# A change to a kernel

A Trainium2 kernel in raw Bass. Each change is traced through the code before it is run; then its result is given, and at the end why.

## The inputs

From the reference program:

~~~python
kernel_name = 'mk_seq_postln_d2_jaxref_r8_4bdee6'
~~~

The reference program's inputs, by name, type and shape:

~~~text
L0_attn_x: float32 [8, 256, 256]
L0_attn_Wq: float32 [16, 128, 256]
L0_attn_Wk: float32 [16, 128, 256]
L0_attn_Wv: float32 [16, 128, 256]
L0_ffn_router_w: float32 [256, 16]
L0_ffn_router_b: float32 [16]
L0_ffn_expert_w: float32 [256, 256]
L0_ffn_expert_b: float32 [256]
L1_attn_W: float32 [512, 256]
L1_attn_b: float32 [512]
L1_ffn_rms_weight: float32 [256]
L1_ffn_router_w: float32 [256, 8]
L1_ffn_w_gate: float32 [8, 256, 128]
L1_ffn_w_up: float32 [8, 256, 128]
L1_ffn_w_down: float32 [8, 128, 256]
L1_ffn_sw_gate: float32 [256, 128]
L1_ffn_sw_up: float32 [256, 128]
L1_ffn_sw_down: float32 [128, 256]
~~~

## The kernel

This version passes the check below. Parts that the changes do not touch are left out, as marked.

~~~python
from contextlib import ExitStack
import concourse.bass as bass
from concourse import mybir
F32 = mybir.dt.float32
BF16 = mybir.dt.bfloat16
I32 = mybir.dt.int32
F32R = mybir.dt.float32r
ACT = mybir.ActivationFunctionType
ALU = mybir.AluOpType
AX = mybir.AxisListType
P = 128
NB, T, C = 8, 256, 256
TT = T // P
NT = NB * TT
HC = 128
NH, HD = 16, 8
# ... lines 17 to 27 left out
LG_SLOT = 6
OT_SLOTS = (6, 7)
# ... lines 30 to 39 stand in the diff
LAG = 3
VW = 32
NEG = -1.0e30
SCALE = float(HD) ** -0.5
LN_EPS = 1e-5
E0 = 16
# ... lines 46 to 52 stand in the diff
Q = 4
QT = NT // Q
QN = QT * P
# ... lines 56 to 62 stand in the diff
        def keep(name, shape, dt=F32):
# ... lines 64 to 104 stand in the diff
            return ctx.enter_context(nc.psum_tensor(name, shape, dt))
        def sem(name):
            return ctx.enter_context(nc.semaphore(name))
        def at_least(eng, s, n):
            if n > 0:
                eng.wait_ge(s, n)
        w_nat = sb("w_nat", [P, 3, P])
# ... lines 112 to 120 stand in the diff
        kT = sb("kT", [P, 2, PAIRS, T], BF16)
        qT = sb("qT", [P, 2, 2, PAIRS, T], BF16)
# ... lines 123 to 135 left out
        rb0 = sb("rb0", [P, E0])
# ... lines 137 to 142 stand in the diff
        obank = psum("obank", [P, 512])
        ld_w = sem("ld_w")
        ld_x = [sem(f"ld_x{b}") for b in range(NB)]
# ... lines 146 to 149 left out
        fill_ps, k_sb, q_sb = sem("fill_ps"), sem("k_sb"), sem("q_sb")
# ... lines 151 to 157 left out
        o_div, added, filled = sem("o_div"), sem("added"), sem("filled")
# ... lines 159 to 182 stand in the diff
            return u, c, c % 2, [4 * u + j for j in js]
        def fill_view(b, f):
            return misc[fills[f] % 2][:, :].bitcast(BF16).rearrange("p (a r t) -> p a r t", a=2, r=2)
        block = ctx.enter_context(nc.Block())
        @block.sync
        def _(sp):
            sp.dma_start(x[:, 0:TT, :], x_in[0].rearrange("(n p) c -> p n c", p=P)).then_inc(ld_x[0], 16)
            for i, w in enumerate((Wq, Wk, Wv)):
                sp.dma_start(w_nat[:, i, :], w[:, 0:HD, 0:HC]).then_inc(ld_w, 16)
            sp.dma_start(r0w[:, :, :], r0_w.rearrange("(k p) e -> p k e", p=P)).then_inc(ld_w, 16)
            sp.dma_start(rb0[:, :], r0_b.partition_broadcast(P)).then_inc(ld_w, 16)
            for b in range(1, NB):
                sp.dma_start(x[:, TT * b:TT * (b + 1), :],
                             x_in[b].rearrange("(n p) c -> p n c", p=P)).then_inc(ld_x[b], 16)
            later = [(m.e0w[:, :, :], e0_w.rearrange("(k p) c -> p k c", p=P)), (m.e0b[:, :], e0_b.partition_broadcast(P)),
# ... lines 198 to 223 stand in the diff
            pool.memset(ident[:, :], 0.0).then_inc(pool_c, 1)
            pool.memset(ident_b[:, :], 0.0).then_inc(pool_c, 1)
            pool.memset(causal[:, :, :], 0.0).then_inc(pool_c, 1)
            pool.memset(half_neg[:, :], -0.5).then_inc(pool_c, 1)
# ... lines 228 to 237 left out
            for par in range(2):
                other = slice(64 - 64 * par, P - 64 * par)
                pool.wait_ge(*((v_fixed, 2) if par == 0 else (q_zero, 1)))
# ... lines 241 to 260 stand in the diff
                pool.affine_select(out=m.same[:, 0, :], in_=m.same[:, 0, :], compare_op=ALU.not_equal, fill=1.0,
                                   base=-E0 * c, pattern=[[-1, E0]], channel_multiplier=1).then_inc(masks, 1)
            pool.wait_ge(masks, NB + 1)
            pool.tensor_copy(m.same[:, 1:, :], m.same[:, 0:1, :].to_broadcast([P, NB - 1, E0])).then_inc(masks, 1)
# ... lines 265 to 270 stand in the diff
                part = probs[:, u, lo:hi, :].rearrange("p c (h t) -> p (c h) t", t=w)[:, :, 0:P]
                pool.affine_select(out=part, in_=part, compare_op=ALU.is_ge, fill=0.0, base=0,
                                   pattern=[[0, 8], [1, P]], channel_multiplier=-1).then_inc(b_cut, 1)
            def add_attn(b):
                for t in range(TT):
                    pool.wait_ge(o_div, TT * b + t + 1)
                    xv = x[:, TT * b + t, 0:HC].rearrange("p (r a d) -> p a r d", a=2, d=HD)
                    pool.tensor_tensor(xv, xv, attn[:, t, :, :, :], ALU.add).then_inc(added, 1)
            def scales(b):
                pool.wait_ge(ln_mv, b + 1)
                at_least(pool, ln_x, TT * b)
# ... lines 282 to 298 stand in the diff
                    cut(s - 2, 1, 2, 6)
# ... lines 300 to 302 left out
                if prev:
# ... lines 304 to 321 stand in the diff
            act.wait_ge(wT_ps, 1)
            act.copy(wT[:, :], misc[0][:, 0:3 * P]).then_inc(wT_sb, 1)
            def nmT_out(b):
                act.wait_ge(nmT_ps, b + 1)
                at_least(act, nm_rows, 32 * b)
                act.copy(nmT[:, :], misc[NMT % 2][:, :].bitcast(BF16)[0:48, 0:T]).then_inc(nmT_sb, 1)
            def inT_out(b):
                act.wait_ge(inT_ps, b + 1)
                act.copy(in_T[:, b % 2, :], misc[INT % 2][:, 0:T]).then_inc(inT_sb, 1)
# ... lines 331 to 344 left out
            def exps(b, k):
# ... lines 346 to 350 left out
                act.activation(probs[:, u, k % 6, :], bbank[n % 3][:, :], ACT.Exp, scale=SCALE).then_inc(b_exp, 1)
            def o_out(b, u):
                act.wait_ge(pv_ps, 2 * b + u + 1)
                if u == 0:
                    at_least(act, ot_ps, TT * (b - 1))
# ... lines 356 to 371 stand in the diff
                    act.wait_ge(b_ps, 12 * (b - 2) + 6 * (f // 2) + 6)
                act.copy(kT[:, b % 2, 2 * f:2 * f + 2, :], fill_view(b, f)[:, 1]).then_inc(k_sb, 1)
            def normalise(b):
                act.wait_ge(ln_rs, 2 * b + 2)
                for t in range(TT):
                    xv = x[:, TT * b + t, :]
                    act.activation(xv, xv, ACT.Identity, bias=shift[:, t:t + 1], scale=rstd[:, t:t + 1]
                                   ).then_inc(ln_x, 1)
# ... lines 380 to 389 stand in the diff
                        qkv_out(s + 1, k - 1)
                    if k in (3, 4) and has(FILL2):
# ... lines 392 to 400 stand in the diff
                        inT_out(s + 2)
# ... lines 402 to 413 stand in the diff
                        o_out(s - 2, 1)
                    if k == 11 and has(NMT):
# ... lines 416 to 419 left out
        def _(dve):
            ticks = [0]
            def tick(ins):
                ticks[0] += 1
                ins.then_inc(dve_c, 1)
                return ticks[0]
# ... lines 426 to 463 left out
            def qk_parts(b, t):
                stack = stacks[:, b % 2]
                q, k = stack[:, 0, t, :, :], stack[:, 1, t, :, :]
                first = stack[:, :, t, :, 0:HD]
# ... lines 468 to 481 left out
            def fill_out(b, f):
# ... lines 483 to 485 left out
                for par in range(2):
                    rows = slice(64 * par, 64 * par + 64)
# ... lines 488 to 533 left out
                def has(n):
                    return uses(s)[n]
# ... lines 536 to 557 left out
        def _(pe):
# ... lines 559 to 582 left out
            def scores_b(b, k):
# ... lines 584 to 590 left out
                for j, pair in enumerate(pairs):
                    mm = pe.matmul(bank[:, j * w:(j + 1) * w], kT[:, b % 2, pair, s0:s0 + P],
                                   qT[:, b % 2, par, pair, t0:T], start=True, stop=True)
                mm.then_inc(b_ps, 1)
            def values(b, u, par):
# ... lines 596 to 603 left out
                for j in range(4):
                    h = 8 * u + 2 * j + par
                    mm = pe.matmul(obank[32 * j:32 * j + 32, par * T + P:(par + 1) * T], vaug[:, b % VB, 1, h, :],
# ... lines 607 to 609 left out
            def free_bank(s, n):
                if (s, n) in ((-2, INT), (-1, QKV1)):
                    return pe.wait_ge(wT_sb, 1)
                a, m = max((a, m) for a in (s - 1, s) for m in range(n % 2, MISC, 2) if uses(a)[m] and (a, m) < (s, n))
                read, per_sequence, nth = emptied[m]
                pe.wait_ge(read, per_sequence * (a + ahead[m]) + nth)
            def nm_rows_T(b):
                free_bank(b - ahead[NMT], NMT)
                pe.wait_ge(nm_tok, b + 1)
                for t in range(TT):
                    mm = pe.transpose(misc[NMT % 2][:, :].bitcast(BF16)[0:48, t * P:(t + 1) * P],
                                      nm[:, t, :, :, :].rearrange("p a i r -> p (a i r)"), ident_b[:, :])
                mm.then_inc(nmT_ps, 1)
            def o_T(b, t):
# ... lines 624 to 626 left out
                for par in range(2):
                    for u in range(2):
                        g = par * 2 + u
                        mm = pe.transpose(misc[(OT0 + t) % 2][:, g * P:(g + 1) * P],
                                          oT[:, b % 2, u, par, t * P:(t + 1) * P], ident[:, :])
                mm.then_inc(ot_ps, 1)
            def in_tr(b):
                free_bank(b - ahead[INT], INT)
                pe.wait_ge(ld_x[b], 16)
                for t in range(TT):
                    mm = pe.transpose(misc[INT % 2][:, t * P:(t + 1) * P], x[:, TT * b + t, 0:HC], ident[:, :])
# ... lines 638 to 643 left out
            def fill(b, f):
# ... lines 645 to 647 left out
                for a in range(2):
                    for r in range(2):
                        for t in range(TT):
                            pair = 2 * f + r
                            mm = pe.transpose(view[:, a, r, t, :],
                                              stacks[:, b % 2, a, t, 2 * pair:2 * pair + 2, :].rearrange("p h d -> p (h d)"),
                                              ident_b[:, :])
                mm.then_inc(fill_ps, 1)
            def x_T(b):
                free_bank(b - ahead[XT], XT)
                pe.wait_ge(ln_x, TT * (b + 1))
                for k in range(2):
                    for t in range(TT):
                        mm = pe.transpose(misc[XT % 2][:, (k * TT + t) * P:(k * TT + t + 1) * P],
                                          x[:, TT * b + t, k * P:(k + 1) * P], ident[:, :])
                mm.then_inc(xT_ps, 1)
            def logits(b):
                free_bank(b - ahead[LG], LG)
                pe.wait_ge(xT_sb, b + 1)
# ... lines 667 to 683 stand in the diff
                for k in range(12):
                    if 0 <= s < NB:
# ... lines 686 to 692 left out
                    if k == XT_SLOT and has(XT):
                        x_T(s - 3)
                    if k == LG_SLOT and has(LG):
# ... lines 696 to 704 stand in the diff
                        in_tr(s + 2)
                    b, kb = (s - 2, k + 12 - LAG) if k < LAG else (s - 1, k - LAG)
                    if 0 <= b < NB:
                        scores_b(b, kb)
                    if k in V1_SLOTS and has(OT0):
                        values(s - 2, 1, k - V1_SLOTS[0])
                    if k in (10, 11) and has(NMT):
# ... lines 712 to 718 stand in the diff
            return ctx.enter_context(nc.psum_tensor(name, shape, dt))
        def sem(name):
            return ctx.enter_context(nc.semaphore(name))
# ... lines 722 to 728 stand in the diff
        nth = sb("nth", [P, 2, P])
# ... lines 730 to 733 left out
        junk = sb("junk", [P, 2 * P], BF16)
        above = sb("above", [P, 2, 2 * P], BF16)
        thr = sb("thr", [P, 2, 4])
        pre = sb("pre", [P, 4])
# ... lines 738 to 755 stand in the diff
        hT_hi = sb("hT_hi", [P, Q, 2, QN])
        hT_lo = sb("hT_lo", [P, Q, 2, QN])
        bst = sb("bst2", [P, NT, 6])
# ... lines 759 to 774 left out
        tr = [psum(f"tr{i}", [P, 512]) for i in range(2)]
# ... lines 776 to 783 stand in the diff
        ln_mv = [sem(f"ln{i}_mv") for i in range(3)]
# ... lines 785 to 794 left out
        dve_c, act_c = sem("dve_c2"), sem("act_c2")
# ... lines 796 to 805 stand in the diff
        for t in range(FIRST_EXPERT + Q * EX + 2):
            stages = [(t - b, q) for q, b in enumerate(BEGIN) if 0 <= t - b < STAGES]
# ... lines 808 to 834 left out
        def normalise(eng, i, q, tiles):
            eng.wait_ge(ln_rs[i], 2 * (q + 1))
            for n in tiles:
                n += QT * q
                if eng is nc.scalar:
                    w = nc.scalar.activation(x[:, n, :], x[:, n, :], ACT.Identity, bias=shift[:, n:n + 1],
                                             scale=rstd[:, n:n + 1])
# ... lines 842 to 849 left out
        def _(sp):
# ... lines 851 to 855 left out
            sp.wait_ge(stored, 16 * NB)
        @block.gpsimd
        def _(pool):
            pool.wait_ge(lower_ok, 1)
            pool.tensor_scalar(frac[:, :], lower[:, :], 2.0 ** -LOW, -0.5, ALU.mult, ALU.add).then_inc(frac_ok, 1)
            for k in range(2):
# ... lines 862 to 867 stand in the diff
                if i > 0:
                    normed(pool, i - 1, q)
                pool.tensor_tensor(rstd[:, n0:n1], mv[:, n0:n1, 1], half_neg[:, 0:QT], ALU.pow
                                   ).then_inc(ln_rs[i], 1)
                pool.wait_ge(ln_rs[i], 2 * q + 1)
                pool.tensor_tensor(shift[:, n0:n1], mv[:, n0:n1, 0], rstd[:, n0:n1], ALU.mult).then_inc(ln_rs[i], 1)
            def sigmoid(q, k):
                pool.wait_ge(z_sb, 4 * q + 2 * k + 1)
                gv = gate[:, q, k, :]
                pool.tensor_scalar(gv, gv, 0.5, 0.5, ALU.mult, ALU.add).then_inc(g_ok, 1)
            def over_rms(q):
                n0, n1 = QT * q, QT * (q + 1)
                pool.wait_ge(ms_ok, q + 1)
                pool.tensor_tensor(rr[:, n0:n1], ss[:, n0:n1], half_neg[:, 0:QT], ALU.pow).then_inc(rr_ok, 1)
# ... lines 882 to 890 left out
            def expert(i, side):
                if i < Q * EX:
                    pool.wait_ge(hi_ok, i + 1)
                    at_least(pool, dn_ps, 2 * (i - 1))
                    for h in range(2):
                        at = slice(h * QN // 2, (h + 1) * QN // 2)
                        pool.tensor_tensor(act_lo[:, i % 2, at].bitcast(F32R), act_in[:, i % 2, at], act_hi[:, i % 2, at],
                                           ALU.subtract).then_inc(lo_ok, 1)
# ... lines 899 to 903 left out
        def _(act):
            def count(r):
                act.wait_ge(cand_ok, r)
                if r == 0:
                    act.wait_ge(pr_sb, 1)
                if r == FIRST_LOW:
# ... lines 910 to 916 stand in the diff
            act.copy(prob[:, :, :], tr[0][:, 0:2 * P].rearrange("p (j t) -> p j t", j=2)).then_inc(prob_ok, 1)
            for k in range(2):
                act.wait_ge(w1_ps, k + 1)
                act.copy(w1T_hi[:, k, :].bitcast(F32R), mm[k][:, :]).then_inc(w1_sb, 1)
# ... lines 921 to 928 stand in the diff
                    act.wait_ge(x2_ps, 2 * q + k + 1)
                    at_least(act, z_ps, 4 * (q - 1))
                    act.copy(x2_hi[:, q % 2, k, :].bitcast(F32R), tr[k][:, :]).then_inc(x2_sb, 1)
            def squash(q, k):
                act.wait_ge(z_ps, 4 * q + 2 * k + 1)
                act.activation(gate[:, q, k, :], zb[0][:, :], ACT.Tanh, bias=b1h[:, k:k + 1],
                               scale=0.5).then_inc(z_sb, 1)
                act.wait_ge(z_ps, 4 * q + 2 * k + 2)
                act.activation(val[:, q, k, :], zb[1][:, :], ACT.Tanh,
                               bias=m.b1[:, 2 + k:3 + k]).then_inc(z_sb, 1)
            def squares(q):
                normed(act, 1, q)
                for n in range(QT * q, QT * (q + 1)):
                    at_least(act, sq_ok, n)
                    act.activation(sq[:, :], x[:, n, :], ACT.Square, accum_out=ss[:, n:n + 1]).then_inc(sq_ok, 1)
            def hT_out(q):
                for k in range(2):
                    act.wait_ge(xr_ps, 2 * q + k + 1)
                    act.activation(hT_hi[:, q, k, :].bitcast(F32R), tr[k][:, :], ACT.Copy,
                                   scale=m.rms[:, k:k + 1]).then_inc(hT_ok, 1)
# ... lines 949 to 965 left out
            def expert(i, side):
                if 0 < i <= Q * EX:
# ... lines 968 to 970 left out
                    act.copy(act_hi[:, j % 2, :].bitcast(F32R), act_in[:, j % 2, :]).then_inc(hi_ok, 1)
                if i < Q * EX:
                    act.wait_ge(gu_ps, 2 * i + 1)
                    at_least(act, act_ok, i - 1)
                    act.activation(half[:, i % 2, :], gb[:, :], ACT.Tanh, scale=0.5).then_inc(sil_ok, 1)
# ... lines 976 to 980 left out
        def _(dve):
            ticks = [0]
            def tick(ins):
# ... lines 984 to 991 stand in the diff
            dve.wait_ge(pr_sb, 1)
            for r in range(ROUNDS):
                now, then = thresholds(r), thr[:, (r + 1) % 2, :]
                at_least(dve, cand_ok, r)
                if r == FIRST_LOW:
                    dve.wait_ge(frac_ok, 1)
                    dve.scalar_tensor_tensor(fine[:, :], upper[:, :], thr[:, r % 2, 0:1], frac[:, :], ALU.subtract,
                                             ALU.add).then_inc(fine_ok, 1)
                    dve.wait_ge(fine_ok, 1)
                values = upper if r < FIRST_LOW else fine
                for j in range(2):
                    w = dve.tensor_scalar(above[:, j, :], values[:, :], now[:, 1 + j:2 + j], None, ALU.is_ge, ALU.add,
                                          accum_out=cnt[:, j:j + 1])
# ... lines 1005 to 1018 stand in the diff
            dve.wait_ge(prob_ok, 1)
            dve.tensor_scalar(over[:, :, :].rearrange("p j t -> p (j t)"), fine[:, :], cand[:, :], None, ALU.is_gt,
# ... lines 1021 to 1025 left out
            dve.wait_ge(counted, ROUNDS + 1)
            for j in range(2):
                v = tick(dve.tensor_tensor_scan(nth[:, j, :], m.ones[:, :], tie[:, j, :], 0.0, ALU.mult, ALU.add))
            dve.wait_ge(totals, ROUNDS + 1)
            v = tick(dve.tensor_copy(tot[:, :], tr[1][:, 8:13]))
            dve.wait_ge(dve_c, v)
# ... lines 1032 to 1043 left out
            dve.tensor_tensor(over[:, :, :], over[:, :, :], prob[:, :, :], ALU.mult).then_inc(chosen, 1)
# ... lines 1045 to 1049 left out
            def statistics(i, q):
# ... lines 1051 to 1053 left out
                dve.wait_ge(dve_c, v)
                for n in range(n0, n1):
                    v = tick(dve.bn_aggr(mv[:, n, :], bst[:, n, :]))
                dve.wait_ge(dve_c, v)
# ... lines 1058 to 1067 stand in the diff
                    dve.wait_ge(g_ok, 2 * q + k + 1)
# ... lines 1069 to 1167 left out
            def add_down(i):
# ... lines 1169 to 1171 left out
                for t in range(QT):
# ... lines 1173 to 1178 left out
                    share = 0.5 if e == 0 else w1[:, n, e - 1:e]
# ... lines 1180 to 1194 left out
        def _(pe):
# ... lines 1196 to 1199 left out
            for k in range(2):
# ... lines 1201 to 1214 stand in the diff
            pe.wait_ge(chosen, 1)
# ... lines 1216 to 1231 left out
                return w
            def linear(q, k):
# ... lines 1234 to 1239 stand in the diff
                        at = slice(d * P, (d + 1) * P)
# ... lines 1241 to 1253 left out
            def h_T(q):
                pe.wait_ge(xr_ok, QT * (q + 1))
                for k in range(2):
                    tr_free(pe, TURN1, q, k)
                    for t in range(QT):
                        w = pe.transpose(tr[k][:, t * P:(t + 1) * P], xr[:, t, k * P:(k + 1) * P], ident[:, :])
# ... lines 1260 to 1265 stand in the diff
                        at = slice(t * P, (t + 1) * P)
# ... lines 1267 to 1275 stand in the diff
                    hidden_T(q)
# ... lines 1277 to 1280 left out
            def gate_up(i):
# ... lines 1282 to 1287 stand in the diff
                        w = three_passes(bank[:, :], (w_hi[:, j, e, k, :], w_lo[:, j, e, k, :]),
                                         (hT_hi[:, q, k, :], hT_lo[:, q, k, :]), k == 0, k == 1)
                    w.then_inc(gu_ps, 1)
            def down(i):
# ... lines 1292 to 1327 left out
~~~

## The check

Each version is built for the chip and then run in the instruction-level simulator with its race detector on. The run must end, and the outputs must be finite and agree with the reference within bounds. A version can fail by a data race, a semaphore race, a deadlock, NaN or inf, wrong values, a read of memory that it has not written, or a refusal by the build. The simulator fills memory that was never written with NaN and refuses most reads of bytes that still belong to an earlier tile.

## Change 1, to the kernel above

~~~diff
--- before.py
+++ after.py
@@ -30,10 +30,6 @@
 SOFT_SLOT = 7
 RES_SLOTS = (7, 8)
 SOFTB_SLOT = 9
-Y_SLOT = 8
-SPLIT_SLOTS = (6, 7, 8)
-ROWS = 27
-N_LATER = 6
 FILL_SLOTS = (9, 10)
 Q_LATE = 1
 VB = 4
@@ -46,7 +42,9 @@
 TOP = NB * T // E0
 BITS, LOW = 30, 14
 ROUNDS, FIRST_LOW = BITS // 2, (BITS - LOW) // 2
-N_TABLES = 6 + 2 * (ROUNDS + 1) + 4
+N_TABLES = 9 + 2 * (ROUNDS + 1) + 3 + 2
+HIGH_FROM = 2
+N_LATER = 12
 E1, TOP1 = 8, 2
 FF = 128
 RMS_EPS = 1e-6
@@ -56,7 +54,8 @@
 ON_DVE = 3
 BEGIN = (0, 1, 3, 5)
 FIRST_EXPERT = 13
-MISC = 14
+MISC = 12
+HELD = 3 * 3 * QT
 def program(nc, x_in, Wq, Wk, Wv, r0_w, r0_b, e0_w, e0_b, W1, b1, rms_w, r1_w, w_gate, w_up, w_down,
             sw_gate, sw_up, sw_down, out):
     with ExitStack() as whole:
@@ -64,41 +63,38 @@
             return whole.enter_context(nc.sbuf_tensor(name, shape, dt))
         m = Kept()
         m.x = keep("x", [P, NT, C])
-        m.y0 = keep("y0", [P, NT, C])
+        m.xT = keep("xT", [P, 2, NB * T])
         m.sg = keep("sg", [P, NT, E0])
         m.ident = keep("ident", [P, P])
         m.half_neg = keep("half_neg", [P, NT])
         m.same = keep("same", [P, NB, E0], BF16)
         m.before = keep("before", [P, NB, E0], BF16)
         m.ones = keep("ones", [P, P])
-        m.step = keep("step", [P, ROUNDS + 1, 4])
-        m.sign = keep("sign", [P, 4])
+        m.e0w = keep("e0w", [P, 2, C])
+        m.e0b = keep("e0b", [P, C])
+        m.e0b_3 = keep("e0b_3", [P, C], BF16)
+        m.share = keep("share", [P, P], BF16)
+        m.gain = keep("gain", [P, ROUNDS + 1, 3])
         m.fan = keep("fan", [P, 4])
         m.fans = keep("fans", [P, ROUNDS + 1, 4])
         m.first = keep("first", [P, 2, 4])
-        m.e0w = keep("e0w", [P, 2, C])
-        m.e0b = keep("e0b", [P, C])
+        m.short = keep("short", [P, 3], BF16)
         m.w1_nat = keep("w1_nat", [P, 4, C])
         m.b1 = keep("b1s", [P, 4])
         m.rms = keep("rms", [P, 2])
         m.r1w = keep("r1w", [P, 2, E1])
-        m.r1_hi = keep("r1_hi", [P, 2, E1])
-        m.r1_lo = keep("r1_lo", [P, 2, E1])
-        m.w_lo = keep("w_lo", [P, 3, E1 + 1, 2, FF])
-        m.w_hi = keep("w_hi", [P, 3, E1 + 1, 2, FF])
-        attention(nc, m, x_in, Wq, Wk, Wv, r0_w, r0_b, e0_w, e0_b, W1, b1, rms_w, r1_w, w_gate, w_up, w_down,
-                  sw_gate, sw_up, sw_down)
+        with nc.sbuf_tensor("w", [P, 3, E1 + 1, 2, FF], F32) as m.w:
+            attention(nc, m, x_in, Wq, Wk, Wv, r0_w, r0_b, e0_w, e0_b, W1, b1, rms_w, r1_w, w_gate, w_up, w_down,
+                      sw_gate, sw_up, sw_down)
         rest_of_layers(nc, m, out)
+class Kept:
+    pass
 def quantum(r):
     return 2.0 ** (BITS - LOW - 2 - 2 * r)
-def weight_row(weights, r):
-    return weights[:, r % 3, r // 3].rearrange("p k f -> p (k f)")
-class Kept:
-    pass
 def attention(nc, m, x_in, Wq, Wk, Wv, r0_w, r0_b, e0_w, e0_b, W1, b1, rms_w, r1_w, w_gate, w_up, w_down,
               sw_gate, sw_up, sw_down):
     with ExitStack() as ctx:
-        x, sg, ident, half_neg, y0 = m.x, m.sg, m.ident, m.half_neg, m.y0
+        x, xT, sg, ident, half_neg = m.x, m.xT, m.sg, m.ident, m.half_neg
         def sb(name, shape, dt=F32):
             return ctx.enter_context(nc.sbuf_tensor(name, shape, dt))
         def psum(name, shape, dt=F32):
@@ -112,9 +108,7 @@
         wT = sb("wT", [P, 3 * P])
         ident_b = sb("ident_b", [P, P], BF16)
         causal = sb("causal", [P, 4, P], BF16)
-        w_in = sb("w_in", [P, 2, 3, 2, FF])
         in_T = sb("in_T", [P, 2, T])
-        xT = sb("xT", [P, 2, 2, T])
         stacks = sb("stacks", [P, 2, 2, TT, NH, 64], BF16)
         rest = sb("rest", [P, TT, 2 * P])
         rest_b = sb("rest_b", [P, TT, 2 * P], BF16)
@@ -137,6 +131,10 @@
         r0w = sb("r0w", [P, 2, E0])
         lg = sb("lg", [P, TT, E0])
         lgm = sb("lgm", [P, TT])
+        e0b_hi = sb("e0b_hi", [P, C], BF16)
+        e0b_mid = sb("e0b_mid", [P, C], BF16)
+        e0b_low = sb("e0b_low", [P, C], BF16)
+        e0b_rest = sb("e0b_rest", [P, C])
         misc = [psum(f"misc{i}", [P, 512]) for i in range(2)]
         abank = [psum(f"abank{i}", [P, 512]) for i in range(2)]
         bbank = [psum(f"bbank{i}", [P, 512]) for i in range(3)]
@@ -159,24 +157,17 @@
         v_fixed, q_zero = sem("v_fixed"), sem("q_zero")
         dve_c, act_c, pool_c = sem("dve_c"), sem("act_c"), sem("pool_c")
         ld_later, masks = sem("ld_later"), sem("masks")
-        ld_e = [sem(f"ld_e{e}") for e in range(E1 + 1)]
-        tables = sem("tables")
-        y0_ps, y0_sb, y0_ok = sem("y0_ps"), sem("y0_sb"), sem("y0_ok")
-        whi_ok, wlo_ok, r1_ok = sem("whi_ok"), sem("wlo_ok"), sem("r1_ok")
+        tables, bias_ok = sem("tables"), sem("bias_ok")
         def uses(s):
             return [0 <= s + ahead[n] < NB for n in range(MISC)]
-        NMT, QKV0, QKV1, FILL2, FILL3, XT, LG, OT0, OT1, Y0, Y1, FILL0, FILL1, INT = range(MISC)
-        ahead = {NMT: -1, QKV0: 1, QKV1: 1, FILL2: 0, FILL3: 0, XT: -3, LG: -3, OT0: -2, OT1: -2, Y0: -3, Y1: -3,
-                 FILL0: 1, FILL1: 1, INT: 2}
+        NMT, QKV0, QKV1, FILL2, FILL3, XT, LG, OT0, OT1, FILL0, FILL1, INT = range(MISC)
+        ahead = {NMT: -1, QKV0: 1, QKV1: 1, FILL2: 0, FILL3: 0, XT: -3, LG: -3, OT0: -2, OT1: -2, FILL0: 1,
+                 FILL1: 1, INT: 2}
         fills = [FILL0, FILL1, FILL2, FILL3]
         emptied = {NMT: (nmT_sb, 1, 1), OT0: (o_div, 2, 1), OT1: (o_div, 2, 2), INT: (inT_sb, 1, 1),
                    QKV0: (part_r, 2, 1), QKV1: (part_r, 2, 2), XT: (xT_sb, 1, 1),
                    LG: (lg_in, 1, 1), FILL0: (q_sb, 8, 2), FILL1: (q_sb, 8, 4),
-                   FILL2: (q_sb, 8, 6), FILL3: (q_sb, 8, 8), Y0: (y0_sb, 2, 1), Y1: (y0_sb, 2, 2)}
-        def raw_row(r):
-            return w_in[:, r // 3 % 2, r % 3].rearrange("p k f -> p (k f)")
-        def rows_of(s):
-            return range(max(3 * s - 3, 0), max(min(3 * s, ROWS), 0))
+                   FILL2: (q_sb, 8, 6), FILL3: (q_sb, 8, 8)}
         def chunk(k):
             u, c = divmod(k, 6)
             js = range(4) if c < 2 else (range(0, 2) if c < 4 else range(2, 4))
@@ -198,26 +189,21 @@
                      (m.w1_nat[:, :, :], W1.rearrange("(n p) c -> p n c", p=P)),
                      (m.b1[:, :], b1.rearrange("(n p) -> p n", p=P)),
                      (m.rms[:, :], rms_w.rearrange("(k p) -> p k", p=P)),
-                     (m.r1w[:, :, :], r1_w.rearrange("(k p) e -> p k e", p=P))]
+                     (m.r1w[:, :, :], r1_w.rearrange("(k p) e -> p k e", p=P)),
+                     (m.w[:, 0, 0], sw_gate.rearrange("(k p) f -> p k f", p=P)),
+                     (m.w[:, 1, 0], sw_up.rearrange("(k p) f -> p k f", p=P)), (m.w[:, 2, 0], sw_down.rearrange("f (k d) -> f k d", k=2)),
+                     (m.w[:, 0, 1:], w_gate.rearrange("e (k p) f -> p e k f", p=P)),
+                     (m.w[:, 1, 1:], w_up.rearrange("e (k p) f -> p e k f", p=P)),
+                     (m.w[:, 2, 1:], w_down.rearrange("e f (k d) -> f e k d", k=2))]
             for dst, src in later:
                 sp.dma_start(dst, src, allow_slow_non_contiguous=True).then_inc(ld_later, 16)
-            def expert_in(e):
-                if e >= 2:
-                    sp.wait_ge(wlo_ok, 3 * (e - 1))
-                gate, up, down = (sw_gate, sw_up, sw_down) if e == 0 else (w_gate[e - 1], w_up[e - 1], w_down[e - 1])
-                sp.dma_start(w_in[:, e % 2, 0], gate.rearrange("(k p) f -> p k f", p=P)).then_inc(ld_e[e], 16)
-                sp.dma_start(w_in[:, e % 2, 1], up.rearrange("(k p) f -> p k f", p=P)).then_inc(ld_e[e], 16)
-                sp.dma_start(w_in[:, e % 2, 2], down.rearrange("f (k d) -> f k d", k=2)).then_inc(ld_e[e], 16)
-            expert_in(0)
             for b in range(NB):
                 sp.wait_ge(nmT_sb, b + 1)
                 for par in range(2):
                     sp.dma_start(qT[64 * par + KS:64 * par + KM, b % 2, par, :, :],
                                  nmT[24 * par:24 * par + 24, :]
                                  ).then_inc(nm_rows, 16)
-                expert_in(b + 1)
             sp.wait_ge(ld_later, 16 * N_LATER)
-            sp.wait_ge(ld_e[E1], 48)
         N_LDW = 16 * (3 + 2)
         @block.gpsimd
         def _(pool):
@@ -241,20 +227,6 @@
                 pool.memset(qT[other, :, par, :, :].bitcast(F32), 0.0).then_inc(q_zero, 1)
             pool.wait_ge(q_zero, 2)
             pool.memset(m.ones[:, :], 1.0).then_inc(pool_c, 1)
-            pool.memset(m.sign[:, 0:3], 1.0).then_inc(tables, 1)
-            pool.memset(m.sign[:, 3:4], -1.0).then_inc(tables, 1)
-            for j in range(4):
-                pool.memset(m.fan[:, j:j + 1], -3.0 if j == 3 else float(j)).then_inc(tables, 1)
-            pool.wait_ge(tables, 6)
-            for r in range(ROUNDS + 1):
-                pool.tensor_scalar(m.step[:, r, :], m.sign[:, :], quantum(r), None, ALU.mult).then_inc(tables, 1)
-                pool.tensor_scalar(m.fans[:, r, :], m.fan[:, :], quantum(r), None, ALU.mult).then_inc(tables, 1)
-            for i, unit in enumerate((1.0, 2.0 ** -LOW)):
-                pool.tensor_scalar(m.first[:, i, :], m.sign[:, :], -0.5 * unit, None, ALU.mult).then_inc(tables, 1)
-            pool.wait_ge(tables, N_TABLES - 2)
-            for i in range(2):
-                pool.tensor_tensor(m.first[:, i, :], m.first[:, i, :], m.fans[:, i * FIRST_LOW, :], ALU.add
-                                   ).then_inc(tables, 1)
             pool.memset(m.same[:, 0, :], 0.0).then_inc(masks, 1)
             for c in range(NB):
                 pool.wait_ge(masks, c + 1)
@@ -265,6 +237,33 @@
             pool.wait_ge(masks, NB + 2)
             pool.affine_select(out=m.before[:, :, :], in_=m.same[:, :, :], compare_op=ALU.is_gt, fill=0.0, base=0,
                                pattern=[[E0, NB], [0, E0]], channel_multiplier=-1).then_inc(masks, 1)
+            pool.memset(m.share[:, :], 1.0 / 32).then_inc(tables, 1)
+            pool.memset(m.short[:, 0:2], -(TOP - 1) / 8.0).then_inc(tables, 1)
+            pool.memset(m.short[:, 2:3], -(NB * T - 2.0 * TOP) / 8.0).then_inc(tables, 1)
+            for j in range(4):
+                pool.memset(m.fan[:, j:j + 1], float(j)).then_inc(tables, 1)
+            pool.memset(m.gain[:, 0, 0:2], quantum(0)).then_inc(tables, 1)
+            pool.memset(m.gain[:, 0, 2:3], -quantum(0)).then_inc(tables, 1)
+            pool.wait_ge(tables, 9)
+            for r in range(ROUNDS + 1):
+                pool.tensor_scalar(m.fans[:, r, :], m.fan[:, :], quantum(r), quantum(r - 1) if r > 0 else 0.0, ALU.mult,
+                                   ALU.add).then_inc(tables, 1)
+                if r > 0:
+                    pool.tensor_scalar(m.gain[:, r, :], m.gain[:, 0, :], quantum(r) / quantum(0), None, ALU.mult
+                                       ).then_inc(tables, 1)
+            for i, unit in enumerate((1.0, 2.0 ** -LOW)):
+                pool.tensor_scalar(m.first[:, i, :], m.fan[:, :], quantum(i * FIRST_LOW), -0.5 * unit, ALU.mult, ALU.add
+                                   ).then_inc(tables, 1)
+            def bias_parts():
+                pool.wait_ge(ld_later, 16 * N_LATER)
+                pool.memset(m.e0b_3[:, :], 0.0).then_inc(bias_ok, 1)
+                pool.tensor_copy(e0b_hi[:, :], m.e0b[:, :]).then_inc(bias_ok, 1)
+                pool.wait_ge(bias_ok, 2)
+                pool.tensor_tensor(e0b_rest[:, :], m.e0b[:, :], e0b_hi[:, :], ALU.subtract).then_inc(bias_ok, 1)
+                pool.wait_ge(bias_ok, 3)
+                pool.tensor_copy(e0b_mid[:, :], e0b_rest[:, :]).then_inc(bias_ok, 1)
+                pool.wait_ge(bias_ok, 4)
+                pool.tensor_tensor(e0b_low[:, :], e0b_rest[:, :], e0b_mid[:, :], ALU.subtract).then_inc(bias_ok, 1)
             def cut(b, u, lo, hi):
                 pool.wait_ge(b_exp, 12 * b + 6 * u + hi)
                 w = P if lo == 0 else T
@@ -282,17 +281,10 @@
                 pool.tensor_tensor(rstd[:, :], mv[:, :, 1], half_neg[:, 0:TT], ALU.pow).then_inc(ln_rs, 1)
                 pool.wait_ge(ln_rs, 2 * b + 1)
                 pool.tensor_tensor(shift[:, :], mv[:, :, 0], rstd[:, :], ALU.mult).then_inc(ln_rs, 1)
-            def weights_low(r):
-                pool.wait_ge(whi_ok, r + 1)
-                pool.tensor_tensor(weight_row(m.w_lo, r).bitcast(F32R), raw_row(r), weight_row(m.w_hi, r), ALU.subtract
-                                   ).then_inc(wlo_ok, 1)
-            def add_bias(b):
-                pool.wait_ge(y0_sb, TT * (b + 1))
-                yv = y0[:, TT * b:TT * (b + 1), :]
-                pool.tensor_tensor(yv, yv, m.e0b[:, :].unsqueeze(1).to_broadcast([P, TT, C]), ALU.add
-                                   ).then_inc(y0_ok, 1)
             for s in range(-2, NB + 3):
                 cur, prev = 0 <= s - 1 < NB, 0 <= s - 2 < NB
+                if s == 2:
+                    bias_parts()
                 if 0 <= s - 3 < NB:
                     scales(s - 3)
                 if prev:
@@ -304,18 +296,8 @@
                     add_attn(s - 2)
                 if cur:
                     cut(s - 1, 1, 0, 2)
-                for r in rows_of(s):
-                    weights_low(r)
-                if s == NB:
-                    pool.wait_ge(r1_ok, 1)
-                    pool.tensor_tensor(m.r1_lo[:, :, :].bitcast(F32R), m.r1w[:, :, :], m.r1_hi[:, :, :], ALU.subtract
-                                       ).then_inc(r1_ok, 1)
-                if 0 <= s - 3 < NB:
-                    add_bias(s - 3)
             pool.wait_ge(tables, N_TABLES)
-            pool.wait_ge(y0_ok, NB)
-            pool.wait_ge(wlo_ok, ROWS)
-            pool.wait_ge(r1_ok, 2)
+            pool.wait_ge(bias_ok, 8)
         N_CONST = 3
         @block.scalar
         def _(act):
@@ -356,16 +338,8 @@
                 act.copy(oT[:, b % 2, u, :, :], obank[:, :].rearrange("p (a t) -> p a t", a=2)).then_inc(o_sb, 1)
             def xT_out(b):
                 act.wait_ge(xT_ps, b + 1)
-                at_least(act, y0_ps, TT * (b - 1))
-                act.copy(xT[:, b % 2, :, :],
+                act.copy(xT[:, :, b * T:(b + 1) * T],
                          misc[XT % 2][:, :].rearrange("p (k t) -> p k t", k=2)).then_inc(xT_sb, 1)
-            def y0_out(b, t):
-                act.wait_ge(y0_ps, TT * b + t + 1)
-                act.copy(y0[:, TT * b + t, :], misc[(Y0 + t) % 2][:, 0:C]).then_inc(y0_sb, 1)
-            def weights_high(r):
-                if r % 3 == 0:
-                    act.wait_ge(ld_e[r // 3], 48)
-                act.copy(weight_row(m.w_hi, r).bitcast(F32R), raw_row(r)).then_inc(whi_ok, 1)
             def fill_out(b, f):
                 act.wait_ge(fill_ps, 4 * b + f + 1)
                 if b >= 2:
@@ -380,10 +354,17 @@
             def lg_out(b):
                 act.wait_ge(lg_sub, b + 1)
                 act.activation(sg[:, TT * b:TT * (b + 1), :], lg[:, :, :], ACT.Exp).then_inc(lg_exp, 1)
+            def bias_rows():
+                act.wait_ge(bias_ok, 5)
+                for i, part in enumerate((e0b_hi, e0b_mid, e0b_low)):
+                    rows = slice(32 * i, 32 * i + 32)
+                    act.copy(m.e0b_3[rows, :], part[rows, :]).then_inc(bias_ok, 1)
             for s in range(-2, NB + 3):
                 def has(n):
                     return uses(s)[n]
                 for k in range(12):
+                    if s == NB + 1 and k == 9:
+                        bias_rows()
                     if k == NMT_SLOT and has(NMT):
                         nmT_out(s - 1)
                     if k in (1, 2) and has(QKV0):
@@ -392,9 +373,6 @@
                         fill_out(s, k - 1)
                     if k == XT_SLOT and has(XT):
                         xT_out(s - 3)
-                    if k == Y_SLOT and has(Y0):
-                        for t in range(TT):
-                            y0_out(s - 3, t)
                     if k in FILL_SLOTS and has(FILL0):
                         fill_out(s + 1, FILL_SLOTS.index(k))
                     elif k == 11 and has(INT):
@@ -402,12 +380,6 @@
                     b, kb = (s - 2, k + 12 - LAG) if k < LAG else (s - 1, k - LAG)
                     if 0 <= b < NB:
                         exps(b, kb)
-                    if k in SPLIT_SLOTS:
-                        for r in rows_of(s)[SPLIT_SLOTS.index(k):SPLIT_SLOTS.index(k) + 1]:
-                            weights_high(r)
-                    if k == 9 and s == NB:
-                        act.wait_ge(ld_later, 16 * N_LATER)
-                        act.copy(m.r1_hi[:, :, :].bitcast(F32R), m.r1w[:, :, :]).then_inc(r1_ok, 1)
                     if k == NORM_SLOT and has(XT):
                         normalise(s - 3)
                     if k == V1_SLOTS[1] and has(OT0):
@@ -667,17 +639,9 @@
                 for t in range(TT):
                     for k in range(2):
                         mm = pe.matmul(misc[LG % 2][:, t * E0:(t + 1) * E0],
-                                       xT[:, b % 2, k, t * P:(t + 1) * P], r0w[:, k, :],
+                                       xT[:, k, (TT * b + t) * P:(TT * b + t + 1) * P], r0w[:, k, :],
                                        start=(k == 0), stop=(k == 1))
                 mm.then_inc(lg_ps, 1)
-            def y0_tile(b, t):
-                free_bank(b - ahead[Y0], Y0 + t)
-                if b == 0 and t == 0:
-                    pe.wait_ge(ld_later, 16 * N_LATER)
-                for k in range(2):
-                    mm = pe.matmul(misc[(Y0 + t) % 2][:, 0:C], xT[:, b % 2, k, t * P:(t + 1) * P], m.e0w[:, k, :],
-                                   start=(k == 0), stop=(k == 1))
-                mm.then_inc(y0_ps, 1)
             for s in range(-2, NB + 3):
                 def has(n):
                     return uses(s)[n]
@@ -696,9 +660,6 @@
                         logits(s - 3)
                     if k in OT_SLOTS and has(OT0):
                         o_T(s - 2, OT_SLOTS.index(k))
-                    if k == Y_SLOT and has(Y0):
-                        for t in range(TT):
-                            y0_tile(s - 3, t)
                     if k in FILL_SLOTS and has(FILL0):
                         fill(s + 1, FILL_SLOTS.index(k))
                     if k == 11 and has(INT):
@@ -712,7 +673,7 @@
                         values(s - 1, 0, k - 10)
 def rest_of_layers(nc, m, out):
     with ExitStack() as ctx:
-        x, sg, ident, half_neg, y0 = m.x, m.sg, m.ident, m.half_neg, m.y0
+        x, xT, sg, ident, half_neg = m.x, m.xT, m.sg, m.ident, m.half_neg
         def sb(name, shape, dt=F32):
             return ctx.enter_context(nc.sbuf_tensor(name, shape, dt))
         def psum(name, shape, dt=F32):
@@ -722,7 +683,10 @@
         def at_least(eng, s, n):
             if n > 0:
                 eng.wait_ge(s, n)
-        w_hi, w_lo, r1_hi, r1_lo = m.w_hi, m.w_lo, m.r1_hi, m.r1_lo
+        w_lo = sb("w_lo", [P, 3, E1 + 1, 2, FF])
+        w_hi = sb("w_hi", [P, 3, E1 + 1, 2, FF])
+        r1_hi = sb("r1_hi", [P, 2, E1])
+        r1_lo = sb("r1_lo", [P, 2, E1])
         prob = sb("prob", [P, 2, P])
         over = sb("over", [P, 2, P])
         tie = sb("tie", [P, 2, P])
@@ -738,18 +702,18 @@
         met = sb("met", [P, 3])
         kth = sb("kth", [P, 1])
         cand = sb("cand", [P, 1])
-        need = sb("need", [P, 3])
         cnt = sb("cnt", [P, 3], BF16)
         lim = sb("lim", [P, 2])
         tot = sb("tot", [P, 5])
         gsum = sb("gsum", [P, NT])
+        hidden = sb("hidden", [P, NT, C])
         w1T = sb("w1T", [P, 2, 2 * C])
         w1T_hi = sb("w1T_hi", [P, 2, 2 * C])
         w1T_lo = sb("w1T_lo", [P, 2, 2 * C])
         x2_hi = sb("x2_hi", [P, 2, 2, QN])
         x2_lo = sb("x2_lo", [P, 2, 2, QN])
         b1h = sb("b1h", [P, 2])
-        hid = y0[:, :, :].rearrange("p (q n) c -> p q (n c)", q=Q).rearrange("p q (k t) -> p q k t", k=2)
+        hid = hidden[:, :, :].rearrange("p (q n) c -> p q (n c)", q=Q).rearrange("p q (k t) -> p q k t", k=2)
         with ExitStack() as first:
             gate = first.enter_context(nc.sbuf_tensor("gate", [P, Q, 2, QN], F32))
             val = first.enter_context(nc.sbuf_tensor("val", [P, Q, 2, QN], F32))
@@ -776,8 +740,10 @@
         mm = [psum(f"mm{i}", [P, 512]) for i in range(4)]
         zb, gb, ub = mm[0:2], mm[2], mm[3]
         dn = [psum(f"dn{i}", [P, 512]) for i in range(2)]
+        y0 = [mm[2:4], mm[0:2], dn, mm[2:4]]
         pr_ps, pr_sb, w1_ps, w1_sb = sem("pr_ps"), sem("pr_sb"), sem("w1_ps"), sem("w1_sb")
         cand_ok, counted, totals = sem("cand_ok"), sem("counted"), sem("totals")
+        y0_ps, y0_add = sem("y0_ps"), sem("y0_add")
         counted_a, lower_ok, frac_ok, fine_ok = sem("counted_a"), sem("lower_ok"), sem("frac_ok"), sem("fine_ok")
         prob_ok = sem("prob_ok")
         chosen, g_ps, g_sb = sem("chosen"), sem("g_ps"), sem("g_sb")
@@ -796,10 +762,12 @@
         stored = sem("stored")
         x2_low, w1_low = sem("x2_low"), sem("w1_low")
         mul_ok, hi_ok, lo_ok = sem("mul_ok"), sem("hi_ok"), sem("lo_ok")
-        hlo_ok = sem("hlo_ok")
+        whi_ok, wlo_ok, hlo_ok, r1_ok = sem("whi_ok"), sem("wlo_ok"), sem("hlo_ok"), sem("r1_ok")
         EX = E1 + 1
         def thresholds(r):
             return m.first[:, r // FIRST_LOW, :] if r in (0, FIRST_LOW) else thr[:, r % 2, :]
+        def row(weights, r):
+            return weights[:, r % 3, r // 3].rearrange("p k f -> p (k f)")
         (ADD, NORM, TURN, LIN0, LIN1, SCAN, HID, NORM1, RMS, SCALE1, TURN1, ROUTE0, ROUTE1) = range(13)
         STAGES = 13
         steps = []
@@ -862,6 +830,13 @@
                 pool.wait_ge(w1_sb, 2 * (k + 1))
                 pool.tensor_tensor(w1T_lo[:, k, :].bitcast(F32R), w1T[:, k, :], w1T_hi[:, k, :], ALU.subtract
                                    ).then_inc(w1_low, 1)
+            for r in range(3 * EX):
+                pool.wait_ge(whi_ok, r + 1)
+                pool.tensor_tensor(row(w_lo, r).bitcast(F32R), row(m.w, r), row(w_hi, r), ALU.subtract
+                                   ).then_inc(wlo_ok, 1)
+            pool.wait_ge(r1_ok, 1)
+            pool.tensor_tensor(r1_lo[:, :, :].bitcast(F32R), m.r1w[:, :, :], r1_hi[:, :, :], ALU.subtract
+                               ).then_inc(r1_ok, 1)
             def scales(i, q):
                 n0, n1 = QT * q, QT * (q + 1)
                 pool.wait_ge(ln_mv[i], q + 1)
@@ -910,7 +885,7 @@
                     act.wait_ge(fine_ok, 1)
                 values = upper if r < FIRST_LOW else fine
                 with nc.allow_low_precision(reason="even whole numbers up to 256"):
-                    act.activation(junk[:, :], values[:, :], ACT.Sign, bias=thresholds(r)[:, 3:4],
+                    act.activation(junk[:, :], values[:, :], ACT.Sign, bias=thresholds(r)[:, 3:4], scale=-1.0,
                                    accum_out=cnt[:, 2:3]).then_inc(counted_a, 1)
             count(0)
             act.wait_ge(lower_ok, 1)
@@ -921,8 +896,16 @@
                 act.copy(w1T[:, k, :], mm[k][:, :]).then_inc(w1_sb, 1)
                 count(k + 1)
             act.mul(b1h[:, :], m.b1[:, 0:2], 0.5).then_inc(act_c, 1)
-            for r in range(3, ROUNDS):
-                count(r)
+            done = 0
+            for r in range(3, ROUNDS + 1):
+                for i in range(done, min(2 * (r - HIGH_FROM), 3 * EX)):
+                    act.copy(row(w_hi, i).bitcast(F32R), row(m.w, i)).then_inc(whi_ok, 1)
+                done = min(2 * (r - HIGH_FROM), 3 * EX)
+                if r < ROUNDS:
+                    count(r)
+            for i in range(done, 3 * EX):
+                act.copy(row(w_hi, i).bitcast(F32R), row(m.w, i)).then_inc(whi_ok, 1)
+            act.copy(r1_hi[:, :, :].bitcast(F32R), m.r1w[:, :, :]).then_inc(r1_ok, 1)
             act.wait_ge(act_c, 1)
             def x2_out(q):
                 for k in range(2):
@@ -984,8 +967,6 @@
                 ticks[0] += 1
                 ins.then_inc(dve_c, 1)
                 return ticks[0]
-            v = tick(dve.memset(need[:, 0:2], float(TOP)))
-            v = tick(dve.memset(need[:, 2:3], 2.0 * TOP - NB * T))
             dve.wait_ge(pr_ps, 1)
             bits = tr[0][:, 0:2 * P].bitcast(I32)
             dve.tensor_scalar(upper[:, :], bits, LOW, None, ALU.logical_shift_right).then_inc(pr_sb, 1)
@@ -1005,14 +986,12 @@
                 w.then_inc(counted, 1)
                 if r == 0:
                     dve.tensor_scalar(lower[:, :], bits, (1 << LOW) - 1, None, ALU.bitwise_and).then_inc(lower_ok, 1)
-                v = tick(dve.scalar_tensor_tensor(pre[:, :], m.sign[:, :], now[:, 0:1], m.fans[:, r + 1, :], ALU.mult,
-                                                  ALU.add))
+                v = tick(dve.tensor_scalar(pre[:, :], m.fans[:, r + 1, :], now[:, 0:1], None, ALU.add))
                 dve.wait_ge(totals, r + 1)
-                v = tick(dve.scalar_tensor_tensor(met[:, :], tr[1][:, 4 * (r % 2):4 * (r % 2) + 3], 1.0, need[:, :],
-                                                  ALU.mult, ALU.is_ge, accum_out=kth[:, :]))
-                dve.wait_ge(dve_c, v)
-                dve.scalar_tensor_tensor(then, m.step[:, r, :], kth[:, :], pre[:, :], ALU.mult, ALU.add
-                                         ).then_inc(cand_ok, 1)
+                v = tick(dve.scalar_tensor_tensor(met[:, :], tr[1][:, 4 * (r % 2):4 * (r % 2) + 3], 0.0, m.gain[:, r, :],
+                                                  ALU.is_gt, ALU.mult, accum_out=kth[:, :]))
+                dve.wait_ge(dve_c, v)
+                dve.tensor_scalar(then, pre[:, :], kth[:, :], None, ALU.add).then_inc(cand_ok, 1)
             dve.wait_ge(cand_ok, ROUNDS)
             v = tick(dve.tensor_scalar(cand[:, :], thr[:, ROUNDS % 2, 0:1], 0.5 * 2.0 ** -LOW, None, ALU.add))
             dve.wait_ge(dve_c, v)
@@ -1058,10 +1037,12 @@
                 tick(dve.tensor_scalar(mv[:, n0:n1, 0], mv[:, n0:n1, 0], -1.0, None, ALU.mult))
                 dve.tensor_scalar(mv[:, n0:n1, 1], mv[:, n0:n1, 1], LN_EPS, None, ALU.add).then_inc(ln_mv[i], 1)
             def add_experts(q):
-                for n in range(QT * q, QT * (q + 1)):
-                    v = tick(dve.scalar_tensor_tensor(x[:, n, :], y0[:, n, :], gsum[:, n:n + 1], x[:, n, :],
-                                                      ALU.mult, ALU.add))
-                dve.wait_ge(dve_c, v)
+                for t in range(QT):
+                    n = QT * q + t
+                    dve.wait_ge(y0_ps, n + 1)
+                    dve.scalar_tensor_tensor(x[:, n, :], y0[q][t // 2][:, (t % 2) * C:(t % 2 + 1) * C],
+                                             gsum[:, n:n + 1], x[:, n, :], ALU.mult, ALU.add).then_inc(y0_add, 1)
+                dve.wait_ge(y0_add, QT * (q + 1))
                 statistics(0, q)
             def recur(q):
                 for k in range(2):
@@ -1201,14 +1182,27 @@
                 for d in range(4):
                     w = pe.transpose(mm[k][:, d * P:(d + 1) * P], m.w1_nat[:, d, k * P:(k + 1) * P], ident[:, :])
                 w.then_inc(w1_ps, 1)
+            def y0_piece(k):
+                n, part = divmod(k, 3)
+                q, t = divmod(n, QT)
+                if k == 3 * QT:
+                    pe.wait_ge(w1_sb, 4)
+                dst = y0[q][t // 2][:, (t % 2) * C:(t % 2 + 1) * C]
+                if part < 2:
+                    pe.matmul(dst, xT[:, part, n * P:(n + 1) * P], m.e0w[:, part, :], start=(part == 0), stop=False)
+                else:
+                    pe.matmul(dst, m.share[:, :], m.e0b_3[:, :], start=False, stop=True).then_inc(y0_ps, 1)
             same = m.same[:, :, :].rearrange("p c e -> p (c e)")
             before = m.before[:, :, :].rearrange("p c e -> p (c e)")
             for r in range(ROUNDS):
+                tot_r = tr[1][:, 4 * (r % 2):4 * (r % 2) + 3]
+                at_least(pe, cand_ok, r - 1)
+                pe.matmul(tot_r, same, m.short[:, :], start=True, stop=False)
                 pe.wait_ge(counted, r + 1)
                 pe.wait_ge(counted_a, r + 1)
-                at_least(pe, cand_ok, r)
-                pe.matmul(tr[1][:, 4 * (r % 2):4 * (r % 2) + 3], same, cnt[:, :], start=True, stop=True
-                          ).then_inc(totals, 1)
+                pe.matmul(tot_r, same, cnt[:, :], start=False, stop=True).then_inc(totals, 1)
+                for k in range(HELD * r // ROUNDS, HELD * (r + 1) // ROUNDS):
+                    y0_piece(k)
             pe.wait_ge(counted, ROUNDS + 1)
             pe.matmul(tr[1][:, 8:11], same, cnt[:, :], start=True, stop=True)
             pe.matmul(tr[1][:, 11:13], before, cnt[:, 1:3], start=True, stop=True).then_inc(totals, 1)
@@ -1234,6 +1228,8 @@
                 for j in range(2):
                     d = 2 * j + k
                     at_least(pe, z_sb, 4 * q + 2 * k + j - 1)
+                    if q == 0 and k == 0 and j == 0:
+                        pe.wait_ge(y0_add, 2 * QT)
                     for c in range(2):
                         if k == 0 and j == 0:
                             pe.wait_ge(x2_low, 2 * q + c + 1)
@@ -1260,6 +1256,7 @@
                     w.then_inc(xr_ps, 1)
             def logits(q):
                 pe.wait_ge(hlo_ok, 2 * (q + 1))
+                pe.wait_ge(r1_ok, 2)
                 tr_free(pe, ROUTE0, q, 0)
                 for t in range(QT):
                     for k in range(2):
@@ -1267,9 +1264,15 @@
                         w = three_passes(tr[0][:, t * E1:(t + 1) * E1], (hT_hi[:, q, k, at], hT_lo[:, q, k, at]),
                                          (r1_hi[:, k, :], r1_lo[:, k, :]), k == 0, k == 1)
                 w.then_inc(lg_ps, 1)
+            def last_y0():
+                pe.wait_ge(y0_add, QT)
+                for k in range(HELD, 3 * NT):
+                    y0_piece(k)
             def stage(g, q):
                 if g == TURN:
                     x2_T(q)
+                    if q == 0:
+                        last_y0()
                 elif g in (LIN0, LIN1):
                     linear(q, g - LIN0)
                 elif g == HID:
@@ -1282,6 +1285,10 @@
                 q, e = divmod(i, EX)
                 if e == 0:
                     pe.wait_ge(hlo_ok, 2 * (q + 1))
+                if q == 0:
+                    pe.wait_ge(wlo_ok, 3 * (e + 1))
+                if i == 0:
+                    pe.wait_ge(y0_add, NT)
                 for j, (bank, free) in enumerate(((gb, mul_ok), (ub, act_ok))):
                     at_least(pe, free, i)
                     for k in range(2):
~~~

### Trace

1. The diff, hunk by hunk.
 - Constants: the y0 and split slots and `ROWS` go; `N_TABLES = 9 + 2 * (ROUNDS + 1) + 3 + 2`; `N_LATER` 12; `MISC` 12; `HELD = 3 * 3 * QT`.
 - Kept tensors: `y0`, `step`, `sign`, `w_lo`, `w_hi`, `r1_hi` and `r1_lo` leave; `xT`, `e0b_3`, `share`, `gain` and `short` come; `m.w` is scoped around `attention`.
 - Attention buffers and semaphores: `w_in` goes, `e0b_hi/mid/low/rest` come; `bias_ok` replaces the y0, `ld_e` and split semaphores.
 - sync: six whole-weight DMAs on `ld_later`; `expert_in` goes.
 - gpsimd: new table builders, `bias_parts`, a new closing wait on `bias_ok`.
 - scalar: `bias_rows`, `xT_out` into the long `xT`; y0 and weight copies go.
 - PE: `logits` reads the long `xT`; `y0_tile` goes.
 - Second half: weight split, `y0_piece` in PSUM (`mm`, `dn`), `short` and `gain` in the search, `y0_ps`, `y0_add`.

2. DMA count. `later` holds `e0w`, `e0b`, `w1_nat`, `b1`, `rms`, `r1w`, which the old `N_LATER = 6` matched, plus six of `m.w`: 12. The wait for 16 * 12 = 192 is met exactly.

3. Does a dropped misc user leave a bank wait unmet? `free_bank` uses `range(n % 2, MISC, 2)`. With the new names, NMT=0, QKV0=1, XT=5, LG=6, OT0=7, OT1=8, FILL0=9, FILL1=10, INT=11. Y0 and Y1 were 9 and 10, an adjacent pair, so parities are unchanged and every `emptied` key still has a name. The removed Y waits guarded only the removed matmuls. This closes.

4. `xT` overwrite. `xT_out(b)` loses `at_least(act, y0_ps, ...)`, but it now writes columns `b*T` to `(b+1)*T`, once each: b=0 writes 0:256, b=7 writes 1792:2048. No slot is reused, so no reader needs protecting. `logits` reads `(TT * b + t) * P`, the same range, after `xT_sb`.

5. Bias chain. `bias_parts` increments `bias_ok` for the memset (1), hi (2), rest (3), mid (4), low (5). `bias_rows` waits for 5, then adds three, giving 8; Pool's final wait is 8. The memset of `e0b_3` precedes the row copies through that 5. Rows 0..31, 32..63 and 64..95 hold the parts and 96..127 zero; `share` is 1/32, so the 128-row product gives the bias once. Pool calls it at s=2 and Act at s=9, so there is no cycle.

6. Table chain, by hand. `ROUNDS = BITS // 2 = 15`, so `N_TABLES = 9 + 2 * 16 + 3 + 2 = 46`. The increments of `tables` follow:
 - `m.share` memset: 1.
 - `m.short[:, 0:2]` and `m.short[:, 2:3]`: 2, reaching 3.
 - `m.fan` for four j: 4, reaching 7.
 - `m.gain[:, 0, 0:2]` and `[:, 0, 2:3]`: 2, reaching 9.
 The middle wait `pool.wait_ge(tables, 9)` is met exactly. In the loop, r=0 adds only `m.fans[:, 0]` (10). r=1 adds fans and gain (12). r=7 ends at 24, and r=15, the last, at 40. That is 16 fans plus 15 gains, because gain sits under `if r > 0`. The two `m.first` writes give 42.
 Does anything else raise `tables`?

7. The passing code resolves that. Its constant is 6 + 32 + 4 = 42, and its printed increments are 2 signs, 4 fans (6), 16 steps and 16 fans (38), 2 firsts (40) and 2 tensor_tensor (42). Its waits at 6 and at `N_TABLES - 2` = 40 fit those printed increments alone. An unprinted increment that could land before such a wait would let it be met too early. Every changed line is in the diff, and the hunk that adds the builders shows all its 27 added lines. So the new total is 42 while `pool.wait_ge(tables, N_TABLES)` at the end of the Pool program asks for 46. Pool waits there for ever.

8. Could a failure come before that wait? Space in attention falls: `y0` (16384 bytes per partition), `w_lo` and `w_hi` (27648 each) and `w_in` (6144) leave, while `w` (27648), 12288 more of `xT` and a few small tensors arrive. The new Pool operands are all SBUF. The Act bias copies start at partitions 0, 32 and 64. No build refusal shows here.

9. The second half, briefly. `rest_of_layers` stands outside the `with` of `m.w`, so `w_lo`, first allocated there with the same shape, would probably take `w`'s bytes. The subtraction would then be in place, row by row, after `whi_ok`. Whether the simulator accepts this aliasing is not needed, since that code is reached only after the attention block ends. `y0_piece` covers k=0..35 in the rounds (35 on the last trip, r=14) and 36..47 in `last_y0`. At k=12, `w1_sb` 4 frees `mm[0:2]`. Two tiles share a bank in sequence; by the Trainium skill's PSUM page, a second start clears bits and not data, so the finished first tile stays.

10. Weighing. The sums at `xT`, `bias_ok`, `ld_later` and misc parity close. The `tables` wait is short by four on every schedule, and Pool's program in the first block cannot finish. The run is forecast to hang there, before any doubt about the aliased weights matters.

Verdict before the run: it deadlocks (chance of passing: 4 in 100).

### Result

The version deadlocked.

~~~text
DeadlockException: Deadlock detected!
simulate(): machine quiescent with 5 timeline(s) still parked — deadlock:
  Core 0: PL is stuck at I-352 (EventSemaphore, just after kernel.py:283): tables (Sem154) is 42 and must be >= 46. Everything found on this core that adds to it has run; PL I-206 (TensorScalarPtr, kernel.py:255) is the last in program order.
  Core 0: ACT is stuck at I-3590 (EventSemaphore, just before kernel.py:888): barrier_Pool_Activation_PE_DVE_SP_release (Sem97) is 0 and must be >= 1. PL I-3599 (EventSemaphore, just before kernel.py:828) would add 4, but comes 4 instructions after I-352, where PL is stuck; 1 more instruction would add to it.
  Core 0: PE is stuck at I-3592 (EventSemaphore, just before kernel.py:1178): barrier_Pool_Activation_PE_DVE_SP_release (Sem97) is 0 and must be >= 1. PL I-3599 (EventSemaphore, just before kernel.py:828) would add 4, but comes 4 instructions after I-352, where PL is stuck; 1 more instruction would add to it.
  Core 0: SP is stuck at I-3596 (EventSemaphore, just before kernel.py:822): barrier_Pool_Activation_PE_DVE_SP_release (Sem97) is 0 and must be >= 1. PL I-3599 (EventSemaphore, just before kernel.py:828) would add 4, but comes 4 instructions after I-352, where PL is stuck; 1 more instruction would add to it.
  Core 0: DVE is stuck at I-3594 (EventSemaphore, just before kernel.py:972): barrier_Pool_Activation_PE_DVE_SP_release (Sem97) is 0 and must be >= 1. PL I-3599 (EventSemaphore, just before kernel.py:828) would add 4, but comes 4 instructions after I-352, where PL is stuck; 1 more instruction would add to it.
~~~

## Trying a fix

Steps 6 and 7 of the trace found this fault: `tables` (Sem154) ends at 42 on PL, while the closing `pool.wait_ge(tables, N_TABLES)` needs 46. The new `N_TABLES` line set it off. A repair must supply 42: 9 memsets, 16 fans, 15 gains and 2 firsts.

~~~diff
--- before.py
+++ after.py
@@ -43,5 +43,5 @@
 BITS, LOW = 30, 14
 ROUNDS, FIRST_LOW = BITS // 2, (BITS - LOW) // 2
-N_TABLES = 9 + 2 * (ROUNDS + 1) + 3 + 2
+N_TABLES = 9 + (ROUNDS + 1) + ROUNDS + 2
 HIGH_FROM = 2
 N_LATER = 12
~~~

The constant becomes 9 + 16 + 15 + 2 = 42, so Pool's wait is met by its own increments and the barrier opens. No instruction or byte is added. The risk lies in the second block, which now runs for the first time: `w_lo` over the bytes of `m.w`, and `tot_r` in one bank with the round before. The counts and threshold arithmetic recounted there close, so a pass is likely. Chance of passing: 85 in 100.

The patched version failed with a data race.

~~~text
PsumBankConflict: PSUM bank conflict (core 0): DVE READ(tr1) and the earlier PE WRITE(tr1) both use PSUM bank 1, partitions 0-31, and nothing orders them: the earlier instruction is PE instruction #1314 and engine DVE is only synchronized with PE instructions through #1311. Two engines may not access one 2048-byte PSUM bank within the same 32-partition quadrant at the same time, reads included and whether or not their bytes overlap (here partitions 0-127 on PE and 0-127 on DVE): the bank is one single-ported RAM per partition and the hardware does not arbitrate. On trn2 the NEFF runs to completion and NRT reports TRAINIUM_NC_ERROR_TYPE_PSUM_COLLISION (NRT_EXEC_COMPLETED_WITH_ERR, code 1004), a colliding read can return corrupted data and a colliding Activation or DVE write is mostly dropped; measured for every pairing of a PE write, an Activation read or write and a DVE read or write in one block, clean across quadrants and across banks. Order the two with a semaphore wait, or put them on different banks. (neuron-cc's scheduler fences such pairs, in a pass concourse does not run; Til
~~~

### A second try, on top of the first

The first fault is gone: the run passes the Pool wait, and a fault it hid now shows. The message, cut at its end, says DVE READ(tr1) and PE WRITE(tr1), PE #1314, share PSUM bank 1 unordered. The change writes `tot_r` with `short` behind only `at_least(pe, cand_ok, r - 1)`. `totals` at r lets DVE read round r - 1's sums while PE writes round r's other four columns. Alternate columns do not separate a bank. The matmul must follow that read, which `cand_ok` at r closes; the `short` matmul stays ahead of `counted`. The same slip threatens `add_experts`: `y0_ps` at n + 1 covers an even tile, while its odd neighbour may still be written in that bank. Waiting for the pair supplies that order.

~~~diff
--- before.py
+++ after.py
@@ -1040,5 +1040,5 @@
                 for t in range(QT):
                     n = QT * q + t
-                    dve.wait_ge(y0_ps, n + 1)
+                    dve.wait_ge(y0_ps, n + 2 - t % 2)
                     dve.scalar_tensor_tensor(x[:, n, :], y0[q][t // 2][:, (t % 2) * C:(t % 2 + 1) * C],
                                              gsum[:, n:n + 1], x[:, n, :], ALU.mult, ALU.add).then_inc(y0_add, 1)
@@ -1197,5 +1197,5 @@
             for r in range(ROUNDS):
                 tot_r = tr[1][:, 4 * (r % 2):4 * (r % 2) + 3]
-                at_least(pe, cand_ok, r - 1)
+                at_least(pe, cand_ok, r)
                 pe.matmul(tot_r, same, m.short[:, :], start=True, stop=False)
                 pe.wait_ge(counted, r + 1)
~~~

`cand_ok` reaches r by an instruction that follows DVE's read of round r - 1, and that round needs nothing later from PE, so no cycle arises. The pair wait asks for at most 16 of 16 `y0_ps` increments, and both tiles of a pair are issued before anything that needs `add_experts` of their quarter. Later banks are guarded by `y0_add`. The remaining risk is a left-out line or the weights' reused bytes. Chance of passing: 85 in 100.

The patched version passed the check.

The run confirms the count of 42 and the order in `tr[1]`; the patched version was not run on a chip. The patch cures both faults and gives up overlap: the `short` matmul waits for DVE's last round, and an even tile's addition waits for its odd neighbour. No run tested the `y0_ps` hunk alone, so its need is not proven. The try names the threat too widely: for quarters 0 to 2, PE issues all 36 pieces before the increment that brings `totals` to `ROUNDS + 1`, and DVE waits for that count before it works on `chosen`, so those tiles are finished by then. Only quarter 3, written in `last_y0`, can be in question, and the lines that place its `add_experts` call are left out. The "other four columns" are three: `4 * (r % 2):4 * (r % 2) + 3`.

## Why change 1 failed

The deciding rule comes from code and message: a wait above the sum of all increments never ends. A chip would hang too, since the Trainium skill's page on hangs lists unsatisfiable semaphore waits as a cause (not run). The tables themselves were complete. Before the change, 6 + 32 + 4 = 42 equalled the kernel's own increments.

The second fault has its rule in the Trainium skill's PSUM page: no two engines may use one bank and quadrant at the same time, even at different columns. Before the change the round's single matmul stood behind `at_least(pe, cand_ok, r)`, so it could not write `tr[1]` until DVE had read the sums of the round before. The old `y0` was added from SBUF, where that bank rule does not apply.

The trace in hindsight. The forecast of a deadlock was right, and steps 6 and 7 decided it. Step 7 rested on reading the old constant as an exact count of the printed increments, and the message confirms that no left-out line adds to `tables`.

Step 9 rested on a guess, that `w_lo` takes the bytes of `w`. The patched version keeps that scoping and passes, so the simulator accepts it, which settles nothing about the chip.

The trace named no second fault. Step 9 stops short on the shared banks: it shows that the first tile's data stay, but does not ask whether DVE may read a bank while PE writes elsewhere in it. The first try's run shows that nothing rules this out in `tr[1]`, where `at_least(pe, cand_ok, r - 1)` was one round short.

To carry over. When a change rewrites a chain of increments that ends in a wait on a named total, recount the increments through every conditional, such as `if r > 0`, and compare the sum with the recomputed constant. When it also loosens a wait in front of a PSUM write, compare banks and 32-partition quadrants, not columns, with every access of another engine that nothing orders against the write.
